# A change to a kernel

A Trainium2 kernel in raw Bass. Each change is traced through the code before it is run; then its result is given, and at the end why.

## The inputs

From the reference program:

~~~python
kernel_name = 'mk_conv_preact_d4_conv_nchw512_r2_dc5b54'
~~~

The reference program's inputs, by name, type and shape:

~~~text
x: float32 [32, 256, 28, 28]
L0_conv_gate_w: float32 [8, 256]
L0_conv_gate_b: float32 [8]
L0_conv_expert_w: float32 [8, 256, 256]
L1_conv_dw_w: float32 [256, 1, 3, 3]
L1_conv_dw_b: float32 [256]
L1_conv_bn1_g: float32 [256]
L1_conv_bn1_b: float32 [256]
L1_conv_bn1_m: float32 [256]
L1_conv_bn1_v: float32 [256]
L1_conv_pw_w: float32 [256, 256, 1, 1]
L1_conv_pw_b: float32 [256]
L1_conv_bn2_g: float32 [256]
L1_conv_bn2_b: float32 [256]
L1_conv_bn2_m: float32 [256]
L1_conv_bn2_v: float32 [256]
L2_conv_Wqkv: float32 [256, 768]
L2_conv_bqkv: float32 [768]
L2_conv_Wln: float32 [256, 256]
L2_conv_bln: float32 [256]
~~~

## The kernel

This version passes the check below. Parts that the changes do not touch are left out, as marked.

~~~python
from contextlib import ExitStack
import concourse.bass as bass
from concourse import mybir
ALU = mybir.AluOpType
ACT = mybir.ActivationFunctionType
F32 = mybir.dt.float32
F32R = mybir.dt.float32r
BF16 = mybir.dt.bfloat16
AX = mybir.AxisListType
P = 128
IMAGES = 32
C = 256
J = C // P
H = W = 28
HW = H * W
HALF = HW // 2
EXPERTS = 8
# ... lines 18 to 20 left out
TOK = 112
M = HW // TOK
BOX_ROWS = 3
STRIPS = 4
SUB = P // STRIPS
PACKED = EXPERTS // STRIPS
GATE_STEPS = 15
XW = HW + 2
UNROLL = 2
STAGES = 7
# ... lines 31 to 38 left out
QUARTER = HW // STRIPS
GN_SQ, GN_VAR, GN_R, GN_DONE = 1, 2, 3, 4
class Image:
# ... lines 42 to 47 left out
    def times(self, per, more=0):
        if self.pair is None:
            return per * self.offset + more
        return self.pair * (per * UNROLL) + (per * self.offset + more)
    @property
    def odd(self):
# ... lines 54 to 61 left out
    def first(self):
# ... lines 63 to 66 left out
class Count:
    def __init__(self, sem, per=1):
        self.sem, self.per = sem, per
    def at(self, image, count=None):
        return image.times(self.per, self.per if count is None else count)
class DmaCount:
    def __init__(self, sems):
        self.sems = sems
    def of(self, image):
        return self.sems[image.odd]
    def at(self, image):
        turn = 16 * (image.offset // 2 + 1)
        return turn if image.pair is None else image.pair * 16 + turn
def build(nc, x, gate_wT, gate_b, expert_rows, mix_pattern, dw_w, channel_params, pw_wT, w_qk, b_qk, w_vT, w_ln, group_mean, ident, out):
    with ExitStack() as ctx:
        def sb(name, shape, dt=F32):
            return ctx.enter_context(nc.sbuf_tensor(name, shape, dt))
        def sem(name):
            return ctx.enter_context(nc.semaphore(name))
        def sig(name, per=1):
            return Count(sem(name), per)
# ... lines 88 to 104 left out
        bn_scale = sb("bn_scale", [P, 2, J])
        bn_shift = sb("bn_shift", [P, 2, J])
        bn_tmp = sb("bn_tmp", [P, 2, J])
        qk_mean = sb("qk_mean", [P, J, 2])
        bqk_mean = sb("bqk_mean", [1, 2])
# ... lines 110 to 117 stand in the diff
        h = sb("h", [P, 2, J, HW])
        pw_masked = sb("pw_masked", [P, J, C])
        x2 = sb("x2", [P, 2, J, HW])
        xn2 = sb("xn2", [P, J, HW])
        xn2_parts = sb("xn2_parts", [P, 2, J, HW], F32R)
        q2 = sb("q2", [P, J, HW])
# ... lines 124 to 126 left out
        q4 = fourth[:, 0:J * HW].rearrange("p (j n) -> p j n", j=J)
        junk = sb("junk", [P, M * C], BF16)
# ... lines 129 to 131 left out
        q_parts = sb("q_parts", [P, 2, J, HW], F32R)
        x3 = sb("x3", [P, J, HW])
# ... lines 134 to 136 left out
        wv_ln = x2[:, 1].rearrange("p j n -> p (j n)")[:, 0:2 * J * C].rearrange("p (w j n) -> p w j n", w=2, j=J)
# ... lines 138 to 141 left out
        gn_in = sb("gn_in", [P, 4, 4])
        gn_avg = sb("gn_avg", [P, 4, 4])
# ... lines 144 to 147 left out
        gn_r, gn_s = gn_rs[:, 0], gn_rs[:, 1]
# ... lines 149 to 151 left out
        z = sb("z", [P, EXPERTS])
        zz = sb("zz", [P, 2, EXPERTS, EXPERTS])
        excess = sb("excess", [P, EXPERTS])
        support = sb("support", [P, 2, EXPERTS])
        tau = sb("tau", [P, 4])
# ... lines 157 to 163 stand in the diff
        ymask = sb("ymask", [P, J])
        k_sum = sb("k_sum", [TOK, M])
        k_eps = sb("k_eps", [TOK, M])
        k_rec = sb("k_rec", [TOK, M])
        k_rec2 = sb("k_rec2", [TOK, M])
# ... lines 169 to 173 left out
        conv_ps = ctx.enter_context(nc.psum_tensor("conv_ps", [P, 4, 512], F32))
        tile_ps = ctx.enter_context(nc.psum_tensor("tile_ps", [P, 3, 512], F32))
        small_ps = ctx.enter_context(nc.psum_tensor("small_ps", [P, 512], F32))
        held = {name: sem(f"held_{name}") for name in ("dve", "pool", "sp")}
        def hold(eng, name):
            eng.sem_inc(held[name], 1)
# ... lines 180 to 183 left out
        setup_act = sem("setup_act")
        setup_pe = sem("setup_pe")
        setup_pool = sem("setup_pool")
        bias_moved = sem("bias_moved")
        x_loaded = DmaCount([sem("x_loaded_even"), sem("x_loaded_odd")])
# ... lines 189 to 195 stand in the diff
        mean_column = sig("mean_column")
# ... lines 197 to 203 stand in the diff
        dw_step = [sig(f"dw_step{j}", TAPS) for j in range(J)]
        h_ready = sig("h_ready", J)
        h_over_sum = sig("h_over_sum", J)
        hmask_step = sig("hmask_step")
        pw_masked_ready = sig("pw_masked_ready", J)
        pw_mm = sig("pw_mm", J)
        y_ready = sig("y_ready", J)
        y_over_sum = sig("y_over_sum", J)
# ... lines 212 to 251 left out
        x_dram = x.rearrange("b (j p) h w -> b p j (h w)", p=P)
        out_dram = out.rearrange("b (j p) h w -> b p j (h w)", p=P)
        def half(j):
            return slice(j * P, (j + 1) * P)
        def split(tile):
            return tile.rearrange("p (a n) -> p a n", a=2)
# ... lines 258 to 262 left out
        def x3_of(E):
            return x1[:, E.odd] if E.pair is None and E.offset == IMAGES - 1 else x3[:]
        def image_rows(tile):
            return tile.rearrange("p (h w) -> p h w", w=W)
        def conv_banks(j):
            return conv_ps[:, 2 * j:2 * j + 2, 0:HALF]
        def run(eng, step):
            first, last = 8, IMAGES - 2
            for t in range(-1, first):
                step(Image(None, t))
            with eng.Fori(first // UNROLL, last // UNROLL) as pair:
# ... lines 274 to 280 left out
        gate_loads = [
            (gmean[:], group_mean),
            (gate_w_sb[:], gate_wT.rearrange("(j p) k -> p j k", p=P)),
            (gate_b_sb[:], gate_b[None, :].to_broadcast([P, EXPERTS])),
# ... lines 285 to 292 left out
            (dw_sb[:], dw_w.rearrange("(j p) a b c -> p j (a b c)", p=P)),
            (idn[:], ident),
            (pw_sb[:], pw_wT.rearrange("(j p) o -> p j o", p=P)),
        ]
# ... lines 297 to 303 stand in the diff
                sp.dma_start(dst, src).then_inc(w_loaded, 16)
            for g in range(PACKED):
                for s in range(STRIPS):
                    sp.dma_start(expert_sb[:, g, s, :], expert_rows[:, g, s, :]).then_inc(experts_loaded, 16)
            def step(t):
                Z, E, F = t + 1, t - 4, t - 5
                if Z.active and (Z.pair is not None or Z.offset > 0):
# ... lines 311 to 317 stand in the diff
                    sp.dma_start(out_dram[E.times(1)], x3[:]).then_inc(stored.of(E), 16)
                if F.in_tail:
                    for j in range(J):
                        sp.wait_ge(tail_step.sem, tail_step.at(F - (IMAGES - TAIL), 5 * (j + 1)))
                        sp.dma_start(out_dram[F.offset][:, j, :], x3_of(F)[:, j, :]).then_inc(tail_stored, 16)
            run(sp, step)
            sp.wait_ge(tail_stored, 16 * J * TAIL)
            for last in (Image(None, IMAGES - TAIL - 2), Image(None, IMAGES - TAIL - 1)):
                sp.wait_ge(stored.of(last), stored.at(last))
                for rows in rows_added:
                    sp.wait_ge(rows.of(last), rows.at(last))
        @block.tensor
        def _(pe):
            def setup():
                pe.wait_ge(w_loaded, LOADED)
                for i in range(J):
                    for d in range(J):
                        mm = nc.tensor.matmul(tile_ps[:, 0, i * C:(i + 1) * C], wvT_sb[:, d, half(i)],
                                              wln_sb[:, d, :], start=(d == 0), stop=(d == J - 1))
                mm.then_inc(setup_pe, 1)
                for o in range(J):
                    for d in range(J):
                        mm = nc.tensor.matmul(tile_ps[:, 1, o:o + 1], wln_sb[:, d, half(o)], bv_col[:, d:d + 1],
# ... lines 341 to 344 left out
                for d in range(J):
                    mm = nc.tensor.matmul(tile_ps[:, 2, 0:C], bv_col[:, d:d + 1].to_broadcast([P, P]), wln_sb[:, d, :],
                                          start=(d == 0), stop=(d == J - 1))
                mm.then_inc(setup_pe, 1)
# ... lines 349 to 358 left out
            def group_means(Z, A, C_, E):
                if A.active:
                    pe.wait_ge(gate_step.sem, gate_step.at(A, 4))
                elif A.started:
# ... lines 363 to 368 stand in the diff
                        pe.wait_ge(gn_sums[layer].sem, gn_sums[layer].at(img))
                nc.tensor.matmul(small_ps[:, 0:16], gmean[:], gn_in[:].rearrange("p l n -> p (l n)"), start=True,
                                 stop=True).then_inc(gn_mm.sem, 1)
            def gate_logits(A):
                pe.wait_ge(gn_read.sem, gn_read.at(A))
                pe.wait_ge(gate_step.sem, gate_step.at(A, 3))
                for j in range(J):
                    mm = nc.tensor.matmul(small_ps[:, 0:EXPERTS], ones[:], gate_in[:, j, :], start=(j == 0),
                                          stop=(j == J - 1))
                mm.then_inc(gate_mm.sem, 1)
            def conv_tile(j, parts, first=True, last=True):
                for i, (wt, act) in enumerate(parts):
                    for a in range(2):
                        mm = nc.tensor.matmul(conv_ps[:, 2 * j + a, 0:HALF], wt[:, half(j)],
                                              act[:, a * HALF:(a + 1) * HALF],
                                              start=(first and i == 0), stop=(last and i == len(parts) - 1),
                                              skip_group_check=True)
                return mm
            def by_parts(wt, act):
                return [(wt[:, u, i, :], act[:, v, i, :]) for i in range(J) for u, v in ((0, 0), (0, 1), (1, 0))]
            def to_tokens(b, bank, source):
                for s, m in enumerate(PAIRS[b]):
                    for i in range(J):
                        mm = nc.tensor.transpose(tile_ps[0:TOK, bank, s * C + i * P:s * C + (i + 1) * P],
                                                 source[:, i, m * TOK:(m + 1) * TOK], idn[:])
                return mm
            def key_sums(D):
# ... lines 396 to 399 left out
                for n in range(2 * M):
                    m, strip = n % M, n % STRIPS
                    weight, keys, cols = (k_rec[:, m:m + 1], k2, slice(0, C)) if n < M else (k_rec2[:, m:m + 1], k4, slice(C, 2 * C))
                    mm = nc.tensor.matmul(tile_ps[strip * SUB:(strip + 1) * SUB, KSUM_BANK, cols],
                                          weight.to_broadcast([TOK, SUB]), keys[:, m, :], start=(m < STRIPS),
                                          stop=(m + STRIPS >= M), skip_group_check=True)
                mm.then_inc(ksum_mm.sem, 1)
            def key_norms(E):
                pe.wait_ge(ksum_read.sem, ksum_read.at(E))
                for c in range(J):
                    mm = nc.tensor.matmul(tile_ps[:, KSUM_BANK, c:c + 1], k_rows[:, 1, half(c)], ones[:, 0:1], start=True,
                                          stop=True, skip_group_check=True)
                mm.then_inc(knorm_mm.sem, 1)
            def attention_weights(E):
                pe.wait_ge(kx_lo.sem, kx_lo.at(E))
                pe.wait_ge(ksum_read.sem, ksum_read.at(E))
                for c in range(J):
                    dst = tile_ps[:, ATTN_BANK, c * C:(c + 1) * C]
                    nc.tensor.matmul(dst, k_rows[:, 0, half(c)], bv_ln[:], start=True, stop=False)
                    for i in range(J):
                        for u, v in ((0, 0), (0, 1), (1, 0)):
                            mm = nc.tensor.matmul(dst, kx_parts[:, u, i, half(c)], w_out[:, v, i, :], start=False,
                                                  stop=(i == J - 1 and u == 1))
                mm.then_inc(attn_w_mm.sem, 1)
            def value_out(B, D, E, F, j):
                wait_free((B, x1_ready, j + 1), (D, y_ready, j + 1), (E, q2_ready, j + 1))
                conv_tile(j, by_parts(w_out, xn2_parts), last=False).then_inc(value_mm.sem, 1)
            def attention_out(E, j):
                pe.wait_ge(attn_lo.sem, attn_lo.at(E))
                pe.wait_ge(q_lo.sem, q_lo.at(E))
                conv_tile(j, by_parts(attn_parts, q_parts), first=False).then_inc(attn_mm.sem, 1)
            def pointwise(C_, halves):
                pe.wait_ge(h_ready.sem, h_ready.at(C_))
                pe.wait_ge(pw_masked_ready.sem, pw_masked_ready.at(C_))
                for j in halves:
                    wait_free((C_ - 1, q2_ready, j + 1), (C_ + 1, x1_ready, j + 1))
                    conv_tile(j, [(pw_masked[:, i, :], h[:, C_.odd, i, :]) for i in range(J)]).then_inc(pw_mm.sem, 1)
            def keys(D):
                pe.wait_ge(xn2_lo.sem, xn2_lo.at(D))
                before = [[(D - 1, attn_lo, J)], [(D - 1, kx_lo, 1)], [(D - 1, knorm_read, 1)], [(D, k2_ready, 2)]]
                for b in range(4):
                    wait_free(*before[b])
                    for s, m in enumerate(PAIRS[b]):
                        dst = tile_ps[0:TOK, K_BANK[b], s * C:(s + 1) * C]
                        nc.tensor.matmul(dst, ones16[:], bqk16[:, C:2 * C], start=True, stop=False)
                        for i in range(J):
                            for u, v in ((0, 0), (0, 1), (1, 0)):
                                mm = nc.tensor.matmul(dst, xn2_parts[:, u, i, m * TOK:(m + 1) * TOK],
                                                      wqk[:, v, i, C:2 * C], start=False, stop=(i == J - 1 and u == 1))
                    mm.then_inc(k_mm.sem, 1)
# ... lines 450 to 453 left out
            def query_sums(D):
                pe.wait_ge(q4_ready.sem, q4_ready.at(D))
                pe.wait_ge(xT_ready.sem, xT_ready.at(D, 4))
                for j in range(J):
                    for s in range(STRIPS):
                        mm = nc.tensor.matmul(tile_ps[s * SUB:(s + 1) * SUB, Q4_BANK, 0:QUARTER], ones[:, 0:SUB],
                                              q4[:, j, s * QUARTER:(s + 1) * QUARTER], start=(j == 0), stop=(j == J - 1),
                                              skip_group_check=True)
                mm.then_inc(q4_sum.sem, 1)
            def query_scales(D):
                pe.wait_ge(alpha_step.sem, alpha_step.at(D))
                pe.wait_ge(xT_ready.sem, xT_ready.at(D, 6))
                for a in range(2):
                    for s in range(2):
                        row = (2 * a + s) * SUB
                        mm = nc.tensor.matmul(tile_ps[:, ALPHA_BANK[a], s * QUARTER:(s + 1) * QUARTER],
                                              idn[:, row:row + 1].to_broadcast([P, P]), q_alpha[:, 1, :], start=True,
                                              stop=True)
                    mm.then_inc(alpha_mm.sem, 1)
# ... lines 473 to 478 left out
            def mix_experts(A):
                pe.wait_ge(experts_loaded, EXPERTS_LOADED)
                pe.wait_ge(gate_step.sem, gate_step.at(A))
                for g in range(PACKED):
                    for s in range(STRIPS):
                        mm = nc.tensor.matmul(small_ps[s * SUB:(s + 1) * SUB, :], mix_w[:, g, :], expert_sb[:, g, s, :],
# ... lines 485 to 501 stand in the diff
                pe.wait_ge(xT_ready.sem, xT_ready.at(D))
                for i in range(J):
                    for m in range(M):
                        mm = nc.tensor.matmul(tile_ps[:, KX_BANK, i * C:(i + 1) * C], xT[:, m, half(i)], k2[:, m, :],
                                              start=(m == 0), stop=(m == M - 1))
                mm.then_inc(kx_mm.sem, 1)
            def step(t):
                Z, A, B, C_, D, E, F = (t + 1 - n for n in range(STAGES))
                if E.active:
                    value_out(B, D, E, F, 0)
                    key_norms(E)
                    attention_weights(E)
                    value_out(B, D, E, F, 1)
                if A.active:
                    gate_logits(A)
                if t.first:
# ... lines 518 to 534 left out
                if t.first:
# ... lines 536 to 540 left out
                if t.pair is not None or t.offset < IMAGES + STAGES - 3:
                    group_means(Z, A, C_, E)
            run(pe, step)
        @block.vector
        def _(dve):
# ... lines 546 to 550 left out
            def parts_of(dst, source):
                did(nc.vector.tensor_copy(dst[:, 0], source))
                did(nc.vector.tensor_tensor(dst[:, 1], source, dst[:, 0].bitcast(F32), ALU.subtract))
            dve.wait_ge(gate_loaded, GATE_LOADED)
            def setup_weights():
                dve.wait_ge(w_loaded, LOADED)
                for j in range(J):
                    for s in range(2):
                        cols = slice(s * C, (s + 1) * C)
                        did(nc.vector.tensor_reduce(qk_mean[:, j, s:s + 1], wqk_raw[:, j, cols], AX.X, ALU.add))
                        did(nc.vector.tensor_scalar(qk_mean[:, j, s:s + 1], qk_mean[:, j, s:s + 1], 1.0 / C, None, ALU.mult))
                        did(nc.vector.tensor_scalar(wqk_raw[:, j, cols], wqk_raw[:, j, cols], qk_mean[:, j, s:s + 1], None,
                                                    ALU.subtract))
                for s in range(2):
                    cols = slice(s * C, (s + 1) * C)
                    did(nc.vector.tensor_reduce(bqk_mean[:, s:s + 1], bqk_row[:, cols], AX.X, ALU.add))
                    did(nc.vector.tensor_scalar(bqk_mean[:, s:s + 1], bqk_mean[:, s:s + 1], 1.0 / C, None, ALU.mult))
                    did(nc.vector.tensor_scalar(bqk_row[:, cols], bqk_row[:, cols], bqk_mean[:, s:s + 1], None,
                                                ALU.subtract))
                did(nc.vector.tensor_copy(bqk_parts[:, 0, :], bqk_row))
                did(nc.vector.tensor_tensor(bqk_rest[:, 0, :], bqk_row, bqk_parts[:, 0, :], ALU.subtract))
# ... lines 572 to 590 left out
            def variances(A):
# ... lines 592 to 596 left out
                nc.vector.tensor_tensor(gn_sq[:], mean, mean, ALU.mult).then_inc(gn.sem, 1)
                dve.wait_ge(gn.sem, gn.at(A, GN_SQ))
                nc.vector.scalar_tensor_tensor(gn_var[:], mean_sq, GN_EPS, gn_sq[:], ALU.add,
                                               ALU.subtract).then_inc(gn.sem, 1)
            def scales_shifts(A):
                dve.wait_ge(gn_sqrt.sem, gn_sqrt.at(A))
                nc.vector.reciprocal(gn_r, gn_sd[:]).then_inc(gn.sem, 1)
                dve.wait_ge(gn.sem, gn.at(A, GN_R))
                nc.vector.scalar_tensor_tensor(gn_s, gn_avg[:, :, 0:2], -1.0, gn_r, ALU.mult,
                                               ALU.mult).then_inc(gn.sem, 1)
            def box_scale(A, F):
# ... lines 608 to 610 left out
                nc.vector.tensor_scalar(box_rs[:], gn_rs[:, :, 3, :], 1.0 / TAPS, None, ALU.mult).then_inc(box_scaled.sem, 1)
            def gate_logits(A):
                s = gate_step
                dve.wait_ge(gn.sem, gn.at(A))
                nc.vector.scalar_tensor_tensor(pooled[:, 0, :], gn_in[:, 0, 0:2], 1.0 / HW, gn_r[:, 0, :], ALU.mult,
                                               ALU.mult).then_inc(s.sem, 1)
                dve.wait_ge(s.sem, s.at(A, 1))
                nc.vector.tensor_tensor(pooled[:, 1, :], pooled[:, 0, :], gn_s[:, 0, :], ALU.add).then_inc(s.sem, 1)
                dve.wait_ge(s.sem, s.at(A, 2))
                nc.vector.tensor_tensor(gate_in[:], gate_w_sb[:],
                                        pooled[:, 1, :].unsqueeze(2).to_broadcast([P, J, EXPERTS]),
                                        ALU.mult).then_inc(s.sem, 1)
            def sparsemax(A):
                s = gate_step
                dve.wait_ge(gate_mm.sem, gate_mm.at(A))
                nc.vector.tensor_tensor(z[:], small_ps[:, 0:EXPERTS], gate_b_sb[:], ALU.add).then_inc(s.sem, 1)
                dve.wait_ge(s.sem, s.at(A, 4))
                nc.vector.tensor_tensor(zz[:, 0], z[:].unsqueeze(1).to_broadcast([P, EXPERTS, EXPERTS]),
                                        z[:].unsqueeze(2).to_broadcast([P, EXPERTS, EXPERTS]),
                                        ALU.subtract).then_inc(s.sem, 1)
# ... lines 631 to 633 left out
                nc.vector.tensor_reduce(excess[:], zz[:, 1], AX.X, ALU.add).then_inc(s.sem, 1)
                dve.wait_ge(s.sem, s.at(A, 7))
                nc.vector.tensor_scalar(support[:, 0, :], excess[:], 1.0, None, ALU.is_lt).then_inc(s.sem, 1)
                nc.vector.scalar_tensor_tensor(support[:, 1, :], excess[:], 1.0, z[:], ALU.is_lt,
                                               ALU.mult).then_inc(s.sem, 1)
                dve.wait_ge(s.sem, s.at(A, 9))
                nc.vector.tensor_reduce(tau[:, 0:2], support[:], AX.X, ALU.add).then_inc(s.sem, 1)
# ... lines 641 to 643 left out
                nc.vector.scalar_tensor_tensor(tau[:, 3:4], tau[:, 1:2], 1.0, tau[:, 2:3], ALU.subtract,
                                               ALU.mult).then_inc(s.sem, 1)
                dve.wait_ge(s.sem, s.at(A, 12))
                nc.vector.scalar_tensor_tensor(gate[:], z[:], tau[:, 3:4], mix_const[:, 0:EXPERTS], ALU.subtract,
                                               ALU.mult).then_inc(s.sem, 1)
                dve.wait_ge(s.sem, s.at(A, 13))
                nc.vector.tensor_reduce(gate_own[:], gate[:].rearrange("p (g k) -> p g k", g=PACKED), AX.X,
                                        ALU.add).then_inc(s.sem, 1)
# ... lines 652 to 655 left out
                nc.vector.scalar_tensor_tensor(mix_w[:], gate_own[:].unsqueeze(2).to_broadcast([P, PACKED, SUB]), zeros[:],
                                               mix_const[:, EXPERTS:].unsqueeze(1).to_broadcast([P, PACKED, SUB]),
                                               ALU.max, ALU.mult).then_inc(s.sem, 1)
            def depthwise(B, turns):
                for j, tap in TAP_TURNS[turns]:
                    if tap == 0:
                        dve.wait_ge(xpad_ready.sem, xpad_ready.at(B, j + 1))
                        if (B - 2).active:
                            dve.wait_ge(pw_mm.sem, pw_mm.at(B - 2))
                    acc = h[:, B.odd, j, :].rearrange("p (h w) -> p h w", w=W)
                    view = xpad[:, j, tap // 3:tap // 3 + H, tap % 3:tap % 3 + W]
                    scalar = dw_sb[:, j, tap:tap + 1]
                    if tap == 0:
                        dve.wait_ge(w_loaded, LOADED)
                        ins = nc.vector.tensor_scalar(acc, view, scalar, None, ALU.mult)
                    else:
                        dve.wait_ge(dw_step[j].sem, dw_step[j].at(B, tap))
                        ins = nc.vector.scalar_tensor_tensor(acc, view, scalar, acc, ALU.mult, ALU.add)
                    ins.then_inc(dw_step[j].sem, 1)
            def h_mask(C_):
                dve.wait_ge(h_over_sum.sem, h_over_sum.at(C_))
# ... lines 677 to 679 left out
            def make_x2(C_):
                dve.wait_ge(y_ready.sem, y_ready.at(C_))
                dve.wait_ge(y_over_sum.sem, y_over_sum.at(C_))
                nc.vector.tensor_scalar(ymask[:], y_over[:], 0.0, None, ALU.is_gt).then_inc(ymask_step.sem, 1)
                dve.wait_ge(ymask_step.sem, ymask_step.at(C_))
                for j in range(J):
# ... lines 686 to 691 stand in the diff
                for j in range(J):
# ... lines 693 to 699 stand in the diff
                    dve.wait_ge(stored.of(E - 1), stored.at(E - 1))
                for j in range(J):
                    if (E - 1).active:
                        dve.wait_ge(x3pad_ready.sem, x3pad_ready.at(E - 1, j + 1))
                    dve.wait_ge(attn_mm.sem, attn_mm.at(E, j + 1))
                    nc.vector.scalar_tensor_tensor(split(x3_of(E)[:, j, :]), conv_banks(j), b_out[:, j:j + 1],
                                                   split(x2[:, E.odd, j, :]), ALU.add, ALU.add,
                                                   accum_out=gn_in[:, 3, j:j + 1]).then_inc(x3_ready.sem, 1)
            def box_in_tail(F):
                s, turn = tail_step, F - (IMAGES - TAIL)
                for rows in rows_added:
                    last = Image(None, IMAGES - TAIL - 1)
                    dve.wait_ge(rows.of(last), rows.at(last))
                for j in range(J):
# ... lines 714 to 716 left out
                    nc.vector.tensor_tensor(rows[:, 1:1 + H, :], pad[:, 1:1 + H, 0:W], inner, ALU.add).then_inc(s.sem, 1)
                    dve.wait_ge(s.sem, s.at(turn, done + 1))
                    nc.vector.tensor_tensor(rows[:, 1:1 + H, :], rows[:, 1:1 + H, :], pad[:, 1:1 + H, 2:2 + W],
                                            ALU.add).then_inc(s.sem, 1)
                    dve.wait_ge(s.sem, s.at(turn, done + 2))
                    nc.vector.tensor_tensor(inner, rows[:, 0:H, :], rows[:, 1:1 + H, :], ALU.add).then_inc(s.sem, 1)
                    dve.wait_ge(s.sem, s.at(turn, done + 3))
                    nc.vector.tensor_tensor(inner, inner, rows[:, 2:2 + H, :], ALU.add).then_inc(s.sem, 1)
                    dve.wait_ge(s.sem, s.at(turn, done + 4))
                    nc.vector.tensor_tensor(image_rows(out), image_rows(out), inner, ALU.add).then_inc(s.sem, 1)
            def box_row_sums(F):
                dve.wait_ge(x3pad_ready.sem, x3pad_ready.at(F))
                dve.wait_ge(setup_pool, SETUP_POOL)
                if (F - 1).active:
                    for rows in rows_added:
                        dve.wait_ge(rows.of(F - 1), rows.at(F - 1))
                nc.vector.tensor_tensor(*row_operands(0), ALU.add).then_inc(row_step.sem, 1)
                dve.wait_ge(row_step.sem, row_step.at(F, 1))
                nc.vector.tensor_tensor(*row_operands(1), ALU.add).then_inc(row_step.sem, 1)
            def q_low(E):
                for j in range(J):
                    dve.wait_ge(q_hi.sem, q_hi.at(E, j + 1))
                    nc.vector.tensor_tensor(q_parts[:, 1, j, :], q2[:, j, :], q_parts[:, 0, j, :].bitcast(F32),
                                            ALU.subtract).then_inc(q_lo.sem, 1)
# ... lines 741 to 745 left out
            def attention_weights_low(E):
                dve.wait_ge(attn_hi.sem, attn_hi.at(E))
                for c in range(J):
                    nc.vector.scalar_tensor_tensor(attn_parts[:, 1, c, :], tile_ps[:, ATTN_BANK, c * C:(c + 1) * C],
                                                   k_inv[:, 1, c:c + 1], attn_parts[:, 0, c, :].bitcast(F32),
                                                   ALU.mult, ALU.subtract).then_inc(attn_lo.sem, 1)
            def x2_low(D):
                for j in range(J):
                    dve.wait_ge(xn2_hi.sem, xn2_hi.at(D, j + 1))
                    nc.vector.tensor_tensor(xn2_parts[:, 1, j, :], xn2[:, j, :], xn2_parts[:, 0, j, :].bitcast(F32),
                                            ALU.subtract).then_inc(xn2_lo.sem, 1)
            def reciprocal_sums(D):
                dve.wait_ge(k2_ready.sem, k2_ready.at(D))
                nc.vector.tensor_scalar(k_eps[:], k_sum[:], DIV_EPS, None, ALU.add).then_inc(rec_step.sem, 1)
# ... lines 760 to 764 left out
                nc.vector.tensor_tensor(k_rec2[:], k_rec[:], k_rec[:], ALU.mult).then_inc(rec_step.sem, 1)
            def q_scales(D):
                dve.wait_ge(q_root.sem, q_root.at(D))
                nc.vector.tensor_scalar(q_alpha[:, 0, :], q_norm[:], NORM_EPS * DIV_EPS, float(HW) ** 0.5, ALU.max,
                                        ALU.mult).then_inc(alpha_step.sem, 1)
# ... lines 770 to 773 left out
            def scale_q(D):
                for a in range(2):
                    dve.wait_ge(alpha_mm.sem, alpha_mm.at(D, a + 1))
                    tokens = q2[:, :, a * HALF:(a + 1) * HALF]
                    nc.vector.tensor_tensor(tokens, tokens, tile_ps[:, ALPHA_BANK[a], 0:HALF].unsqueeze(1).to_broadcast([P, J, HALF]),
                                            ALU.mult).then_inc(qa_ready.sem, 1)
            def kx_low(E):
                dve.wait_ge(kx_hi.sem, kx_hi.at(E))
                nc.vector.tensor_tensor(kx_parts[:, 1], tile_ps[:, KX_BANK, :].rearrange("p (i c) -> p i c", i=J),
                                        kx_parts[:, 0].bitcast(F32), ALU.subtract).then_inc(kx_lo.sem, 1)
            def step(t):
                Z, A, B, C_, D, E, F = (t + 1 - n for n in range(STAGES))
# ... lines 786 to 793 left out
                    key_norms(E)
                    q_low(E)
                if B.active:
                    depthwise(B, slice(0, 1))
                if E.active:
# ... lines 799 to 804 stand in the diff
                    x2_low(D)
                if E.active:
                    make_x3(E)
                if B.active:
                    depthwise(B, slice(1, 3))
                if C_.active:
                    h_mask(C_)
                if F.in_tail:
# ... lines 813 to 818 stand in the diff
                    depthwise(B, slice(3, 12))
                if D.active:
                    q_scales(D)
                if C_.active:
                    make_x2(C_)
                if B.active and not D.active:
                    depthwise(B, slice(12, None))
# ... lines 826 to 829 left out
                if B.active and D.active:
                    depthwise(B, slice(12, None))
# ... lines 832 to 835 left out
        def _(act):
# ... lines 837 to 850 left out
            def sum_squares(layer, img, source, ready):
                for j in range(J):
                    act.wait_ge(ready.sem, ready.at(img, j + 1))
                    nc.scalar.activation(junk[:, j * HW:(j + 1) * HW], source[:, j, :], ACT.Square,
                                         accum_out=gn_in[:, layer, 2 + j:3 + j]).then_inc(gn_sums[layer].sem, 1)
            def normalise(A, layer, outs, source, signal):
                act.wait_ge(gn.sem, gn.at(A))
                for j in range(J):
                    nc.scalar.activation(outs[j], source[j], ACT.Identity, bias=gn_s[:, layer, j:j + 1],
                                         scale=gn_r[:, layer, j:j + 1]).then_inc(signal.sem, 1)
            def normalise_x2(A, D):
# ... lines 862 to 864 left out
                normalise(A, 2, [xn2[:, j, :] for j in range(J)], [x2[:, D.odd, j, :] for j in range(J)], xn2_ready)
            def normalise_x3(F):
# ... lines 867 to 870 left out
                act.wait_ge(box_scaled.sem, box_scaled.at(F))
                for j in range(J):
                    nc.scalar.activation(x3pad[:, j, 1:1 + H, 1:1 + W], image_rows(x3_of(F)[:, j, :]),
                                         ACT.Identity, bias=box_rs[:, 1, j:j + 1],
# ... lines 875 to 900 stand in the diff
                act.wait_ge(qa_ready.sem, qa_ready.at(D))
                for j in range(J):
                    nc.scalar.copy(q_parts[:, 0, j, :], q2[:, j, :]).then_inc(q_hi.sem, 1)
            def copy_tokens(D, tiles):
# ... lines 905 to 907 left out
                for m in tiles:
                    act.wait_ge(xT_mm.sem, xT_mm.at(D, m // 2 + 1))
                    nc.scalar.activation(xT[:, m, :], tile_ps[0:TOK, XT_BANK[m // 2], m % 2 * C:(m % 2 + 1) * C],
                                         ACT.Identity, scale=k_rec[:, m:m + 1]).then_inc(xT_ready.sem, 1)
            def key_rows(E):
# ... lines 913 to 915 left out
                nc.scalar.copy(k_rows[:], tile_ps[:, KSUM_BANK, :].rearrange("p (a c) -> p a c", a=2)).then_inc(ksum_read.sem, 1)
            def key_norms(E):
                act.wait_ge(knorm_mm.sem, knorm_mm.at(E))
                nc.scalar.activation(k_norm[:], tile_ps[:, KSUM_BANK, 0:J], ACT.Sqrt, scale=1.0 / SUB).then_inc(knorm_read.sem, 1)
            def fourth_powers(D):
                act.wait_ge(k2_ready.sem, k2_ready.at(D))
                act.wait_ge(q4_sum.sem, q4_sum.at(D))
                nc.scalar.activation(k4[:], k2[:], ACT.Square).then_inc(k4_ready.sem, 1)
            def attention_weights_high(E):
                act.wait_ge(attn_w_mm.sem, attn_w_mm.at(E))
                act.wait_ge(kinv_step.sem, kinv_step.at(E))
                for c in range(J):
                    nc.scalar.activation(attn_parts[:, 0, c, :], tile_ps[:, ATTN_BANK, c * C:(c + 1) * C],
                                         ACT.Identity, scale=k_inv[:, 1, c:c + 1]).then_inc(attn_hi.sem, 1)
            def x2_high(D):
# ... lines 931 to 933 left out
                for j in range(J):
                    nc.scalar.copy(xn2_parts[:, 0, j, :], xn2[:, j, :]).then_inc(xn2_hi.sem, 1)
            def relu_h(B, j):
                act.wait_ge(dw_step[j].sem, dw_step[j].at(B))
                nc.scalar.activation(h[:, B.odd, j, :], h[:, B.odd, j, :], ACT.Relu, bias=bn_shift[:, 0, j:j + 1],
                                     scale=bn_scale[:, 0, j:j + 1]).then_inc(h_ready.sem, 1)
# ... lines 940 to 955 stand in the diff
                    act.wait_ge(x3_ready.sem, x3_ready.at(C_ - 2))
                act.wait_ge(pw_mm.sem, pw_mm.at(C_, j + 1))
                nc.scalar.activation(split(x2[:, C_.odd, j, :]), conv_banks(j), ACT.Relu,
                                     bias=bn_shift[:, 1, j:j + 1],
                                     scale=bn_scale[:, 1, j:j + 1]).then_inc(y_ready.sem, 1)
            def square_k(D, m):
# ... lines 962 to 965 left out
                nc.scalar.activation(k2[:, m, :], tile_ps[0:TOK, K_BANK[m // 2], m % 2 * C:(m % 2 + 1) * C], ACT.Square,
                                     accum_out=k_sum[:, m:m + 1]).then_inc(k2_ready.sem, 1)
            def square_q(D):
                if (D - 1).active:
                    act.wait_ge(q_lo.sem, q_lo.at(D - 1))
                for j in range(J):
                    act.wait_ge(q_mm.sem, q_mm.at(D, j + 1))
                    nc.scalar.activation(split(q2[:, j, :]), conv_banks(j), ACT.Square,
                                         bias=bq_col[:, j:j + 1]).then_inc(q2_ready.sem, 1)
            def fourth_powers_q(D):
                if (D - 1).active:
                    act.wait_ge(ksum_mm.sem, ksum_mm.at(D - 1))
                for j in range(J):
                    act.wait_ge(q2_ready.sem, q2_ready.at(D, j + 1))
                    nc.scalar.activation(q4[:, j, :], q2[:, j, :], ACT.Square).then_inc(q4_ready.sem, 1)
# ... lines 981 to 985 left out
            def kx_high(E):
# ... lines 987 to 989 left out
                nc.scalar.copy(kx_parts[:, 0], tile_ps[:, KX_BANK, :].rearrange("p (i c) -> p i c", i=J)
                               ).then_inc(kx_hi.sem, 1)
            def step(t):
                Z, A, B, C_, D, E, F = (t + 1 - n for n in range(STAGES))
# ... lines 994 to 1016 left out
                if C_.active:
                    sum_over_h(C_, 1)
                if t.first:
                    setup()
# ... lines 1021 to 1028 stand in the diff
                    fourth_powers_q(D)
                if C_.active:
                    relu_y(C_, 0)
                    sum_over_y(C_, 0)
                    relu_y(C_, 1)
# ... lines 1034 to 1037 left out
                if E.active:
                    junk_free((Z, gn_sums[0]))
                    sum_squares(3, E, x3_of(E), x3_ready)
                if D.active:
                    fourth_powers(D)
                if C_.active:
                    junk_free((E, gn_sums[3]), (Z, gn_sums[0]))
# ... lines 1045 to 1050 stand in the diff
                if D.active:
                    q_high(D)
                    kx_high(D)
            run(act, step)
        @block.gpsimd
        def _(pool):
# ... lines 1057 to 1063 left out
            nc.gpsimd.memset(gn_in[:], 0.0).then_inc(setup_pool, 1)
            nc.gpsimd.memset(below[:, 0:1], -DW_BELOW).then_inc(setup_pool, 1)
            nc.gpsimd.memset(below[:, 1:2], -PW_BELOW).then_inc(setup_pool, 1)
            def normalise_x1(A, B, C_):
# ... lines 1068 to 1070 left out
                    for count in dw_step:
                        pool.wait_ge(count.sem, count.at(C_))
                hold(pool, "pool")
                for j in range(J):
                    nc.gpsimd.tensor_scalar(xpad[:, j, 1:1 + H, 1:1 + W],
# ... lines 1076 to 1081 stand in the diff
                for n in range(BOX_ROWS):
                    if n:
                        pool.wait_ge(rows_added[n - 1].of(F), rows_added[n - 1].at(F))
                    hold(pool, "pool")
                    rows = row_sums[:, :, n:n + H, :].rearrange("p j h w -> p j (h w)")
                    pool.dma_start(out_dram[F.times(1)], rows, accum_op=ALU.add).then_inc(rows_added[n].of(F), 16)
            def mask_weights(C_):
# ... lines 1089 to 1092 left out
                hold(pool, "pool")
                for j in range(J):
                    nc.gpsimd.tensor_scalar(pw_masked[:, j, :], pw_sb[:, j, :], hmask[:, j:j + 1], 0.0, ALU.mult,
                                            ALU.add).then_inc(pw_masked_ready.sem, 1)
            def step(t):
                Z, A, B, C_, D, E, F = (t + 1 - n for n in range(STAGES))
                if B.active:
                    normalise_x1(A, B, C_)
                if C_.active:
# ... lines 1102 to 1107 stand in the diff
SETUP_DVE = SETUP_BN + 10 + 2 + 2 + 3
SETUP_CENTRED = 12 + 6
SETUP_POOL = 10
K_BANK, XT_BANK, KX_BANK = [0, 1, 2, 0], [1, 2, 0, 1], 1
Q4_BANK, ALPHA_BANK, KSUM_BANK, ATTN_BANK = 2, [0, 2], 2, 0
def kernel(x, L0_conv_gate_w, L0_conv_gate_b, L0_conv_expert_w, L1_conv_dw_w, L1_conv_dw_b, L1_conv_bn1_g,
# ... lines 1114 to 1119 left out
    group_mean = ((c[:, None] // GROUP) == (c[None, :] // GROUP)).astype(np.float32) / (GROUP * HW)
# ... lines 1121 to 1151 left out
~~~

## The check

Each version is built for the chip and then run in the instruction-level simulator with its race detector on. The run must end, and the outputs must be finite and agree with the reference within bounds. A version can fail by a data race, a semaphore race, a deadlock, NaN or inf, wrong values, a read of memory that it has not written, or a refusal by the build. The simulator fills memory that was never written with NaN and refuses most reads of bytes that still belong to an earlier tile. The race detector takes semaphore waits and drains, with what follows from them, as order. Queue order serves between TensorE's matmuls and transposes, except in the row-tile case below; on another engine it does not order a compute instruction's write after an earlier compute instruction's read, whatever the distance. It also counts as data races, when nothing orders them, two engines on one PSUM bank and 32-partition quadrant, reads included; two matmuls from different row tiles of one tiling mode into one bank and quadrant; and two Pool instructions in which different Q7 cores both read or both write the same 16 partitions, the cores being counted from each operand's start partition. A wait on an engine's compute instruction covers its earlier compute instructions. Most reads of SBUF or PSUM bytes last written under another tensor's name are refused, padding included.

## Change 1, to the kernel above

~~~diff
--- before.py
+++ after.py
@@ -110,8 +110,9 @@
         bq_col = sb("bq_col", [P, J])
         b_out = sb("b_out", [P, J])
         bv_ln = sb("bv_ln", [P, C])
-        x0 = sb("x0", [P, 2, J, XW])
-        mixed = sb("mixed", [P, J * C])
+        x0 = sb("x0", [P, 2, J, HW])
+        x0_parts = sb("x0_parts", [P, 2, J, XW], F32R)
+        mixed_parts = sb("mixed_parts", [P, 2, J * C], F32R)
         mix_w = sb("mix_w", [P, PACKED, SUB])
         x1 = sb("x1", [P, 2, J, HW])
         xpad = sb("xpad", [P, J, PH, PW])
@@ -157,7 +158,7 @@
         gate = sb("gate", [P, EXPERTS])
         gate_own = sb("gate_own", [P, PACKED])
         below = sb("below", [P, 2])
-        over = sb("over", [P, 2, J, HW], BF16)
+        over = sb("over", [P, 2, HW], BF16)
         h_over = sb("h_over", [P, J])
         hmask = sb("hmask", [P, J])
         y_over = sb("y_over", [P, J])
@@ -189,7 +190,7 @@
         stored = DmaCount([sem("stored_even"), sem("stored_odd")])
         rows_added = [DmaCount([sem(f"rows{n}_added_even"), sem(f"rows{n}_added_odd")]) for n in range(BOX_ROWS)]
         gn = sig("gn", GN_DONE)
-        gn_sums = [sig(f"gn_sums{n}", 2 * J if n == 0 else J) for n in range(4)]
+        gn_sums = [sig(f"gn_sums{n}", J) for n in range(4)]
         gn_mm = sig("gn_mm")
         gn_read = sig("gn_read")
         gn_sqrt = sig("gn_sqrt")
@@ -197,7 +198,11 @@
         gate_step = sig("gate_step", GATE_STEPS)
         gate_mm = sig("gate_mm")
         mix_mm = sig("mix_mm")
-        mixed_ready = sig("mixed_ready", J)
+        mixed_hi = sig("mixed_hi", J)
+        mixed_lo = sig("mixed_lo", J)
+        mean_low = sig("mean_low")
+        x0_hi = sig("x0_hi", J)
+        x0_lo = sig("x0_lo", J)
         conv0_mm = sig("conv0_mm", J)
         x1_ready = sig("x1_ready", J)
         xpad_ready = sig("xpad_ready", J)
@@ -297,7 +302,7 @@
         GATE_LOADED, LOADED, EXPERTS_LOADED = 16 * len(gate_loads), 16 * len(loads), 16 * PACKED * STRIPS
         @block.sync
         def _(sp):
-            sp.dma_start(x0[:, 0, :, 0:HW], x_dram[0]).then_inc(x_loaded.sems[0], 16)
+            sp.dma_start(x0[:, 0], x_dram[0]).then_inc(x_loaded.sems[0], 16)
             for dst, src in gate_loads:
                 sp.dma_start(dst, src).then_inc(gate_loaded, 16)
             for dst, src in loads:
@@ -311,7 +316,7 @@
                     if (Z - 2).active:
                         sp.wait_ge(x1_ready.sem, x1_ready.at(Z - 2))
                         hold(sp, "sp")
-                    sp.dma_start(x0[:, Z.odd, :, 0:HW], x_dram[Z.times(1)]).then_inc(x_loaded.of(Z), 16)
+                    sp.dma_start(x0[:, Z.odd], x_dram[Z.times(1)]).then_inc(x_loaded.of(Z), 16)
                 if E.active and not E.in_tail:
                     sp.wait_ge(x3_ready.sem, x3_ready.at(E))
                     hold(sp, "sp")
@@ -363,6 +368,7 @@
                     pe.wait_ge(gn_read.sem, gn_read.at(A))
                 if Z.active:
                     pe.wait_ge(gn_sums[0].sem, gn_sums[0].at(Z))
+                    pe.wait_ge(x0_hi.sem, x0_hi.at(Z))
                 for img, layer, made in ((A, 1, x1_ready), (C_, 2, x2_ready), (E, 3, x3_ready)):
                     if img.active:
                         pe.wait_ge(made.sem, made.at(img))
@@ -485,17 +491,20 @@
                                               start=(g == 0), stop=(g == PACKED - 1), skip_group_check=True)
                 mm.then_inc(mix_mm.sem, 1)
             def mixed_conv(A):
-                pe.wait_ge(mean_column.sem, mean_column.at(A))
-                pe.wait_ge(mixed_ready.sem, mixed_ready.at(A))
+                pe.wait_ge(mean_low.sem, mean_low.at(A))
+                pe.wait_ge(x0_lo.sem, x0_lo.at(A))
+                pe.wait_ge(mixed_lo.sem, mixed_lo.at(A))
                 for j in range(J):
                     wait_free((A - 2, y_ready, j + 1), (A - 1, x1_ready, j + 1))
-                    for i in range(J):
-                        for a in range(2):
-                            more = a
-                            mm = nc.tensor.matmul(conv_ps[:, 2 * j + a, 0:HALF + more],
-                                                  mixed[:, i * C + j * P:i * C + (j + 1) * P],
-                                                  x0[:, A.odd, i, a * HALF:(a + 1) * HALF + more],
-                                                  start=(i == 0), stop=(i == J - 1), skip_group_check=True)
+                    for n, (u, v) in enumerate(((0, 0), (0, 1), (1, 0))):
+                        for i in range(J):
+                            for a in range(2):
+                                width = HALF + 2 * a
+                                mm = nc.tensor.matmul(conv_ps[:, 2 * j + a, 0:width],
+                                                      mixed_parts[:, u, i * C + j * P:i * C + (j + 1) * P],
+                                                      x0_parts[:, v, i, a * HALF:a * HALF + width],
+                                                      start=(n == 0 and i == 0), stop=(u == 1 and i == J - 1),
+                                                      skip_group_check=True)
                     mm.then_inc(conv0_mm.sem, 1)
             def keys_x(D):
                 pe.wait_ge(k2_ready.sem, k2_ready.at(D))
@@ -686,6 +695,17 @@
                     y = x2[:, C_.odd, j, :]
                     nc.vector.scalar_tensor_tensor(y, y, ymask[:, j:j + 1], x1[:, C_.odd, j, :], ALU.mult, ALU.add,
                                                    accum_out=gn_in[:, 2, j:j + 1]).then_inc(x2_ready.sem, 1)
+            def mean_lows(A):
+                dve.wait_ge(mean_column.sem, mean_column.at(A))
+                nc.vector.tensor_tensor(x0_parts[:, 1, :, HW:XW], gn_avg[:, 0, 0:2].unsqueeze(2).to_broadcast([P, J, 2]),
+                                        x0_parts[:, 0, :, HW:XW].bitcast(F32), ALU.subtract).then_inc(mean_low.sem, 1)
+            def mixed_low(A):
+                dve.wait_ge(mixed_hi.sem, mixed_hi.at(A))
+                for i in range(J):
+                    cols = slice(i * C, (i + 1) * C)
+                    nc.vector.scalar_tensor_tensor(mixed_parts[:, 1, cols], small_ps[:, cols], gn_r[:, 0, i:i + 1],
+                                                   mixed_parts[:, 0, cols].bitcast(F32), ALU.mult,
+                                                   ALU.subtract).then_inc(mixed_lo.sem, 1)
             def make_x1(A):
                 if (A - 2).active:
                     dve.wait_ge(x2_ready.sem, x2_ready.at(A - 2))
@@ -693,7 +713,7 @@
                     dve.wait_ge(conv0_mm.sem, conv0_mm.at(A, j + 1))
                     shift = conv_ps[:, 2 * j + 1, HALF:HALF + 1]
                     nc.vector.scalar_tensor_tensor(split(x1[:, A.odd, j, :]), conv_banks(j), shift,
-                                                   split(x0[:, A.odd, j, 0:HW]), ALU.subtract, ALU.add,
+                                                   split(x0[:, A.odd, j, :]), ALU.subtract, ALU.add,
                                                    accum_out=gn_in[:, 1, j:j + 1]).then_inc(x1_ready.sem, 1)
             def make_x3(E):
                 if (E - 1).active and not (E - 1).in_tail:
@@ -799,6 +819,7 @@
                     attention_weights_low(E)
                 if A.active:
                     sparsemax(A)
+                    mean_lows(A)
                 if t.first:
                     setup_weights()
                 if D.active:
@@ -813,6 +834,8 @@
                     box_in_tail(F)
                 elif F.active:
                     box_row_sums(F)
+                if A.active:
+                    mixed_low(A)
                 if D.active:
                     reciprocal_sums(D)
                 if B.active:
@@ -875,26 +898,32 @@
                                          scale=box_rs[:, 0, j:j + 1]).then_inc(x3pad_ready.sem, 1)
             def mean_columns(A):
                 act.wait_ge(gn_read.sem, gn_read.at(A))
-                nc.scalar.copy(x0[:, A.odd, :, HW], gn_avg[:, 0, 0:2]).then_inc(mean_column.sem, 1)
+                if (A - 1).active:
+                    act.wait_ge(conv0_mm.sem, conv0_mm.at(A - 1))
+                nc.scalar.copy(x0_parts[:, 0, :, HW:XW], gn_avg[:, 0, 0:2].unsqueeze(2).to_broadcast([P, J, 2])
+                               ).then_inc(mean_column.sem, 1)
             def scaled_mix(A):
                 act.wait_ge(gn.sem, gn.at(A))
                 act.wait_ge(mix_mm.sem, mix_mm.at(A))
                 if (A - 1).active:
                     act.wait_ge(conv0_mm.sem, conv0_mm.at(A - 1))
                 for i in range(J):
-                    nc.scalar.activation(mixed[:, i * C:(i + 1) * C], small_ps[:, i * C:(i + 1) * C], ACT.Identity,
-                                         scale=gn_r[:, 0, i:i + 1]).then_inc(mixed_ready.sem, 1)
-            def x0_sum(Z, n):
-                func, first = ((ACT.Square, 2), (ACT.Identity, 0))[n // J]
-                j = n % J
-                if n == 0:
+                    nc.scalar.activation(mixed_parts[:, 0, i * C:(i + 1) * C], small_ps[:, i * C:(i + 1) * C], ACT.Identity,
+                                         scale=gn_r[:, 0, i:i + 1]).then_inc(mixed_hi.sem, 1)
+            def x0_squares(Z, j):
+                if j == 0:
                     act.wait_ge(x_loaded.of(Z), x_loaded.at(Z))
                     if (Z - 1).active:
                         act.wait_ge(gate_step.sem, gate_step.at(Z - 1, 1))
-                if n >= J:
-                    act.wait_ge(gn_sums[0].sem, gn_sums[0].at(Z, n - J + 1))
-                nc.scalar.activation(junk[:, j * HW:(j + 1) * HW], x0[:, Z.odd, j, 0:HW], func,
-                                     accum_out=gn_in[:, 0, first + j:first + j + 1]).then_inc(gn_sums[0].sem, 1)
+                nc.scalar.activation(junk[:, j * HW:(j + 1) * HW], x0[:, Z.odd, j, :], ACT.Square,
+                                     accum_out=gn_in[:, 0, 2 + j:3 + j]).then_inc(gn_sums[0].sem, 1)
+            def x0_high(Z):
+                act.wait_ge(x_loaded.of(Z), x_loaded.at(Z))
+                if (Z - 1).active:
+                    act.wait_ge(conv0_mm.sem, conv0_mm.at(Z - 1))
+                for j in range(J):
+                    nc.scalar.activation(x0_parts[:, 0, j, 0:HW], x0[:, Z.odd, j, :], ACT.Identity,
+                                         accum_out=gn_in[:, 0, j:j + 1]).then_inc(x0_hi.sem, 1)
             def q_high(D):
                 if (D - 1).active:
                     act.wait_ge(attn_mm.sem, attn_mm.at(D - 1))
@@ -940,16 +969,18 @@
             def sum_over_h(B, j):
                 if (B - 1).active:
                     act.wait_ge(hmask_step.sem, hmask_step.at(B - 1))
-                    act.wait_ge(h_over_sum.sem, h_over_sum.at(B - 1, j + 1))
+                if j or (B - 1).active:
+                    act.wait_ge(h_over_sum.sem, h_over_sum.at(B, j))
                 act.wait_ge(h_ready.sem, h_ready.at(B, j + 1))
-                nc.scalar.activation(over[:, 0, j, :], h[:, B.odd, j, :], ACT.Relu, bias=below[:, 0:1],
+                nc.scalar.activation(over[:, 0, :], h[:, B.odd, j, :], ACT.Relu, bias=below[:, 0:1],
                                      accum_out=h_over[:, j:j + 1]).then_inc(h_over_sum.sem, 1)
             def sum_over_y(C_, j):
                 if (C_ - 1).active:
                     act.wait_ge(ymask_step.sem, ymask_step.at(C_ - 1))
-                    act.wait_ge(y_over_sum.sem, y_over_sum.at(C_ - 1, j + 1))
+                if j or (C_ - 1).active:
+                    act.wait_ge(y_over_sum.sem, y_over_sum.at(C_, j))
                 act.wait_ge(y_ready.sem, y_ready.at(C_, j + 1))
-                nc.scalar.activation(over[:, 1, j, :], x2[:, C_.odd, j, :], ACT.Relu, bias=below[:, 1:2],
+                nc.scalar.activation(over[:, 1, :], x2[:, C_.odd, j, :], ACT.Relu, bias=below[:, 1:2],
                                      accum_out=y_over[:, j:j + 1]).then_inc(y_over_sum.sem, 1)
             def relu_y(C_, j):
                 if (C_ - 2).active:
@@ -1021,8 +1052,8 @@
                 for m in range(M):
                     if D.active:
                         square_k(D, m)
-                    if Z.active and 0 < m <= 2 * J:
-                        x0_sum(Z, m - 1)
+                    if Z.active and 0 < m <= J:
+                        x0_squares(Z, m - 1)
                 if D.active:
                     square_q(D)
                     copy_tokens(D, range(6))
@@ -1045,6 +1076,8 @@
                     sum_squares(2, C_, x2[:, C_.odd], x2_ready)
                 if t.first:
                     act.wait_ge(setup_dve, SETUP_DVE)
+                if Z.active:
+                    x0_high(Z)
                 if A.active:
                     junk_free((C_, gn_sums[2]), (Z, gn_sums[0]))
                     sum_squares(1, A, x1[:, A.odd], x1_ready)
@@ -1076,6 +1109,13 @@
                                             x1[:, B.odd, j, :].rearrange("p (h w) -> p h w", w=W),
                                             gn_r[:, 1, j:j + 1], gn_s[:, 1, j:j + 1], ALU.mult,
                                             ALU.add).then_inc(xpad_ready.sem, 1)
+            def x0_low(Z):
+                for j in range(J):
+                    pool.wait_ge(x0_hi.sem, x0_hi.at(Z, j + 1))
+                    if j == 0:
+                        hold(pool, "pool")
+                    nc.gpsimd.tensor_tensor(x0_parts[:, 1, j, 0:HW], x0[:, Z.odd, j, :], x0_parts[:, 0, j, 0:HW].bitcast(F32),
+                                            ALU.subtract).then_inc(x0_lo.sem, 1)
             def add_rows(F):
                 pool.wait_ge(row_step.sem, row_step.at(F))
                 pool.wait_ge(stored.of(F), stored.at(F))
@@ -1102,6 +1142,8 @@
                     mask_weights(C_)
                 if F.active and not F.in_tail:
                     add_rows(F)
+                if Z.active:
+                    x0_low(Z)
             run(pool, step)
 SETUP_PARTS = 12 + 6 + 5
 SETUP_BN = SETUP_PARTS + 2
~~~

### Trace

1. Hunks in order:
 - `x0` narrows to HW. `x0_parts` [P,2,J,786] and `mixed_parts` [P,2,512] in F32R are new; `mixed` goes.
 - `over` loses its J axis.
 - `gn_sums[0]` counts J instead of 2J.
 - Five semaphores replace `mixed_ready`: `mixed_hi`, `mixed_lo`, `mean_low`, `x0_hi`, `x0_lo`.
 - The SP loads fill plain `x0`.
 - `group_means` adds a wait on `x0_hi`.
 - `mixed_conv` becomes three part products with widths 392 and 394.
 - DVE gains `mean_lows` and `mixed_low`; `make_x1` reads the narrower `x0`.
 - ACT writes the high mean columns and high mix. `x0_sum` splits into `x0_squares` and `x0_high`.
 - `sum_over_h` and `sum_over_y` share one row of `over` for both j.
 - Pool gains `x0_low(Z)` at the end of its step.

2. Shapes in `mixed_conv`. HALF = 392. For a=0 the slice is 0:392. For a=1 it is 392:786, 394 columns, and XW = 786. The output 0:394 fits the 512 fp32 of one bank. Column 392 of bank 2j+1 is the product with the mean column 784, which `make_x1` reads as `HALF:HALF+1`. Column 393 has data too, since `mean_columns` writes HW:XW for both columns.

3. Accumulation flags. For each j the order is n=0 (i=0,1), n=1, n=2. `start` is true only at n=0, i=0, once per bank. `stop` is true at (u,v)=(1,0), i=1. Each bank gets hi·hi, hi·lo and lo·hi, 6 matmuls. Both operands are F32R and start at partition 0. No row tiles arise.

4. Does `x0_high` overwrite image A's parts before PE has read them? It waits for `conv0_mm.at(Z - 1)`, count 2·(offset of Z): Z=0 skips it, Z=1 needs 2, Z=10 needs 20, Z=31 needs 62. Z−1 is A. Pool's `x0_low(Z)` waits for `x0_hi.at(Z, j+1)`, which follows that wait, so its write to part 1 is ordered too. Pool's earlier read of part 0 for A precedes `x0_lo(A)`, which PE awaited before `conv0_mm(A)`.

5. Can `x0` be reloaded while still read? SP waits for `x1_ready.at(Z - 2)`. That follows `conv0_mm(Z-2)`, which follows `x0_lo(Z-2)` and `x0_hi(Z-2)`. The squares are covered because `group_means` waited for `gn_sums[0]` earlier on PE. Pool and DVE read `x0` without a wait on `x_loaded`; ACT's wait on it lies behind `x0_hi`, which both inherit.

6. `gn_in[:,0,j]` is now written by `x0_high(Z)`. The DVE reader `pooled[:, 0, :]` for A comes before `gate_step(A,1)`, and that chain leads through the mix to `conv0_mm(A)`. The previous group-means matmul is earlier on PE. The squares columns keep their wait on `gate_step.at(Z - 1, 1)`. The next reader waits for both `gn_sums[0]` and the new `x0_hi.at(Z)`. The default count J matches two squares per image; no printed wait still expects four.

7. `mean_lows(A)` on DVE reads `gn_avg` and part 0 after `mean_column(A)`. Its write to part 1 comes after `conv0_mm(A-1)` through ACT's new wait. Might `gn_avg` be replaced during this read? PE awaits `mean_low(A)` in `mixed_conv` before the step's `group_means` matmul, and a new average needs that matmul, so the replacement is later whichever engine writes it.

8. PSUM collision in `small_ps`: ACT's `scaled_mix` and DVE's `mixed_low` both read the bank. DVE waits for `mixed_hi.at(A)`, full J, so both ACT reads have finished. PE writes the bank next in `group_means`, after awaiting `mixed_lo`. The part-1 write of `mixed_parts` is behind `conv0_mm(A-1)` through `mixed_hi`. `gn_r` is rewritten only after the next `gn_sqrt`, downstream of the next group matmul. The operand mix of one PSUM tensor, one SBUF tensor and a [P,1] scalar is legal for VectorE.

9. Pool legality: `x0_low` has SBUF operands only, each core on its own 16 partitions from partition 0. No Pool PSUM access arises. `hold` stands after the j=0 wait; j=1 only adds its own wait.

10. `over` with one row: is the write of j=1 ordered after that of j=0? `h_over_sum.at(B, 1)` is 2·offset+1, so yes. For j=0 with B−1 active, `at(B, 0)` is 2·offset, both sums of B−1. Image 0, j=0 waits for no earlier sum and is the first write. `hmask_step(B-1)` and `ymask_step` still guard the accumulators. The printed `sum_over_h(C_, 1)` needs its j=0 call earlier in ACT order; that call is in left-out lines.

11. Deadlock through `x0_high`: it waits for `conv0_mm(A)` just ahead of `sum_squares(1, A, ...)`, which already needs `x1_ready(A)` and therefore `conv0_mm(A)`. The ACT work behind it (`q_high`, `kx_high`) serves the next step's E. Pool waits at its step's end for `x0_hi(Z)`; PE needs `x0_lo(Z)` only in the next step. At the first trip, `setup_dve` is awaited before `x0_high`, while PE's setup stands before `group_means`, so no printed cycle forms.

12. Deadlock through `mixed_low`: DVE waits for `mixed_hi(A)` before `reciprocal_sums(D)`. ACT's `copy_tokens(D)` uses `k_rec`, and PE's `keys_x` uses its result. If `scaled_mix` or `mix_experts` stood after those, a cycle would result. Their calls lie in left-out lines, so no printed line shows one. The same holds for `mean_columns` against `mean_lows`.

13. Values: ACT rounds the high part into F32R, and DVE or Pool subtracts it from the full fp32 value. The dropped lo·lo term is tiny. `accum_out` in `x0_high` sums fp32 results, so means stay accurate.

14. Space: `x0` −32, `x0_parts` +12576, `mixed_parts` +2048, `over` −3136, net +11456 bytes per partition. The visible large tensors suggest a fairly full SBUF, but several declarations are left out, so the total cannot be formed. Four extra semaphores net are small against the 256 on the core, of which some are reserved.

15. Weighing: the riskiest new access is the single-buffered `x0_parts` overwritten by `x0_high(Z)`, closed by `act.wait_ge(conv0_mm.sem, conv0_mm.at(Z - 1))`. The DVE read of `small_ps` is closed by the full `mixed_hi` wait. What remains is the unseen call order around `scaled_mix` and the SBUF total. The forecast is a pass.

Verdict before the run: it passes the check (chance of passing: 77 in 100).

### Result

The version passed the check.

## Why change 1 passed

A near version failed with a data race:

~~~text
PsumBankConflict: PSUM bank conflict (core 0): DVE READ(small_ps) and the earlier Activation READ(small_ps) both use PSUM bank 7, partitions 0-31, and nothing orders them: the earlier instruction is Activation instruction #22 and engine DVE is only synchronized with Activation instructions through #21.
Prior Instruction I-5943 : ACT Activation out=[dt.float32r@mixed_parts_set+256:[[1024, 128], [1, 256]]] in=[dt.float32@small_ps_set+256:[[512, 128], [1, 256]], 0, dt.float32@gn_rs_set+1:[[16, 128], [1, 1]], 0] func=ActivationFunctionType.Identity  update:S[mixed_hi]++1
[cut]
~~~

From that version to this one:

~~~diff
--- before.py
+++ after.py
@@ -701,6 +701,6 @@
                                         x0_parts[:, 0, :, HW:XW].bitcast(F32), ALU.subtract).then_inc(mean_low.sem, 1)
             def mixed_low(A):
+                dve.wait_ge(mixed_hi.sem, mixed_hi.at(A))
                 for i in range(J):
-                    dve.wait_ge(mixed_hi.sem, mixed_hi.at(A, i + 1))
                     cols = slice(i * C, (i + 1) * C)
                     nc.vector.scalar_tensor_tensor(mixed_parts[:, 1, cols], small_ps[:, cols], gn_r[:, 0, i:i + 1],
~~~

The easiest place to break is `small_ps`, one PSUM bank read by two engines for the same mix. ACT's `scaled_mix` reads columns 0:256, then 256:512, and raises `mixed_hi` once per read. DVE's new `mixed_low` reads the same columns to form the low part. In this version `dve.wait_ge(mixed_hi.sem, mixed_hi.at(A))` stands before the loop. With `mixed_hi = sig("mixed_hi", J)` it asks for both increments, so both ACT reads are over before the first DVE read.

The near version waited inside the loop for `mixed_hi.at(A, i + 1)`. At i = 0 that covers only the first ACT read. The message shows exactly this: DVE is synchronised through Activation instruction #21, while #22 (I-5943) reads `small_ps_set+256`, scales by `gn_rs_set+1` and writes `mixed_parts_set+256`, the i = 1 copy. The DVE instruction is not named by number; it is likely the i = 0 `scalar_tensor_tensor`.

Its columns 0:256 are disjoint from ACT's, so the data dependency was correct. The rule that decides is per bank and 32-partition quadrant, reads included. It comes from the check and the message, and the Trainium skill's PSUM page agrees: two engines' reads of one bank and quadrant at once raise `PSUM_COLLISION` on trn2 and mostly return wrong data. The near version was not run on a chip.

The trace in hindsight. The forecast was right. Step 8 decided it: it asked about both engines reading the bank and closed it with the full J wait, the very line that the near version lacked. The numbers recount: net 11456 bytes, `conv0_mm` counts 2, 20 and 62, six matmuls per bank, four semaphores net. Steps 11 and 12 rested on left-out call order (PE's setup, `scaled_mix`, `mix_experts`, `mean_columns`), step 7 on the unseen call of `mixed_conv`, step 10 on the unseen j = 0 call of `sum_over_h`, and step 14 could not form the space total. The pass settles the doubts over deadlock and space, and finds no race in that order in the simulator.

To carry over. When a change lets a second engine read a PSUM tile that another engine reads in pieces, check that its first read waits for the last piece in that bank and quadrant, not just for the piece with the same columns.
